# A change to a kernel

A Trainium2 kernel in raw Bass for eight cores. Each change is traced through the code before it is run; then its result is given, and at the end why.

## The inputs

From the reference program:

~~~python
kernel_name = 'mk_seq_preln_d1_jaxref_1024_ff8b7b'
def setup_inputs(seed: int = 0):
    np.random.seed(seed)
    _w = jnp.asarray
    def _L0_attn_setup():
        import jax, jax.numpy as jnp
        import numpy as np
        D = 1024
        key = jax.random.key(seed)
        k0, k1, k2, k3 = jax.random.split(key, 4)
        x = jax.random.normal(k0, (4, 2048, D), dtype=jnp.float32)
        Wk = jax.random.normal(k1, (D, D), dtype=jnp.float32) * 0.02
        Wq = jax.random.normal(k2, (D, D), dtype=jnp.float32) * 0.02
        Wv = jax.random.normal(k3, (D, D), dtype=jnp.float32) * 0.02
        return {'x': x, 'Wk': Wk, 'Wq': Wq, 'Wv': Wv}
    _L0_attn_in = _L0_attn_setup()
    def _L0_ffn_setup():
        import jax, jax.numpy as jnp
        import numpy as np
        B, S, IN, OUT = (4, 8192, 1024, 1024)
        EPS = 1e-06
        def _xla_quantized_matmul(x2d, weight_q, weight_scale):
            amax = jnp.max(jnp.abs(x2d), axis=-1, keepdims=True)
            x_scale = jnp.maximum(amax, EPS) / 127.0
            x_q = jnp.clip(jnp.round(x2d / x_scale), -128, 127).astype(jnp.int8)
            acc = jax.lax.dot_general(x_q, weight_q, (((1,), (1,)), ((), ())), preferred_element_type=jnp.int32)
            return acc.astype(jnp.float32) * x_scale * weight_scale[None, :]
        key = jax.random.key(seed)
        k1, k2, k3, k4 = jax.random.split(key, 4)
        x = jax.random.normal(k1, (B, S, IN), dtype=jnp.float32)
        weight_q = jax.random.randint(k2, (OUT, IN), -128, 128, dtype=jnp.int32).astype(jnp.int8)
        weight_scale = jax.random.uniform(k3, (OUT,), dtype=jnp.float32, minval=0.001, maxval=0.01)
        bias = jax.random.normal(k4, (OUT,), dtype=jnp.float32) * 0.01
        return {'x': x, 'weight_q': weight_q, 'weight_scale': weight_scale, 'bias': bias}
    _L0_ffn_in = _L0_ffn_setup()
    _d = {
        "L0_attn_x": _L0_attn_in["x"],
        "L0_attn_Wk": _L0_attn_in["Wk"],
        "L0_attn_Wq": _L0_attn_in["Wq"],
        "L0_attn_Wv": _L0_attn_in["Wv"],
        "L0_ffn_weight_q": _L0_ffn_in["weight_q"],
        "L0_ffn_weight_scale": _L0_ffn_in["weight_scale"],
        "L0_ffn_bias": _L0_ffn_in["bias"],
    }
    _x0 = _d["L0_attn_x"]
    _d["L0_attn_x"] = jax.random.normal(jax.random.fold_in(jax.random.key(seed), 1), (8, 2048, 1024), dtype=_x0.dtype)
    del _x0
    return _d
~~~

## The kernel

This version passes the check below. Parts that the changes do not touch are left out, as marked.

~~~python
import numpy as np
import ml_dtypes
from contextlib import ExitStack
import concourse.bass as bass
import concourse.mybir as mybir
from concourse.bass_utils import run_bass_kernel_spmd
F32 = mybir.dt.float32
BF16 = mybir.dt.bfloat16
I8 = mybir.dt.int8
AF = mybir.ActivationFunctionType
ALU = mybir.AluOpType
AX = mybir.AxisListType
S, D = 2048, 1024
NT = S // 128
KC = D // 128
C_RND = 12582912.0
NEG_MASK = -1.0e30
LN_EPS = 1e-5
Q_EPS = 1e-6
NQB = 6
NV = 2 * NT
NM = 2 * KC
NQ = 2 * KC
NF = 2 * KC
FPT = 4
NX = 6
NT0 = 4
NTA = 6
ORDER = [t for z in range(NT // 2) for t in (NT - 1 - z, z)]
LAGA = 2
LAG = 4
LATE = NT - LAG - 1
NTP = NT - 2
SEMS = (
    "d_wqt", "d_wsb", "d_bb",
    "d_wv0", "d_wv1", "d_wv2", "d_wv3", "d_wv4", "d_wv5", "d_wv6", "d_wv7", "d_wq0", "d_wq1", "d_wq2", "d_wq3",
    "d_wk0", "d_wk1", "d_wk2", "d_wk3",
    "d_x0", "d_x1", "d_x2", "d_x3", "d_x4", "d_x5",
    "d_xr0", "d_xr1", "d_y0", "d_y1", "d_AT0", "d_AT1", "d_xqT0", "d_xqT1",
    "s_zero", "s_eps", "s_bn", "s_stat", "s_ln", "s_rstd", "s_xn",
    "s_trx", "s_xnT0", "s_xnT", "s_grp", "s_evV", "s_evW", "s_evF0", "s_evF",
    "s_sc", "s_max", "s_bias", "s_exp", "s_lsum", "s_linv",
    "s_av", "s_x1", "s_x1b",
    "s_bn2", "s_stat2", "s_negm2", "s_ln2", "s_rstd2", "s_nmr2", "s_xn1",
# ... lines 45 to 47 left out
def build_nc():
    nc = bass.Bass("TRN2", target_bir_lowering=False,
                   dynamic_dma_scratch_size=8192)
    x_h = nc.dram_tensor("x", [S, D], F32, kind="ExternalInput").ap()
    wqT_h = nc.dram_tensor("wqT", [D, D], F32, kind="ExternalInput").ap()
    wkT_h = nc.dram_tensor("wkT", [D, D], F32, kind="ExternalInput").ap()
    wv_h = nc.dram_tensor("wv", [D, D], F32, kind="ExternalInput").ap()
    wqt_h = nc.dram_tensor("wqt", [D, D], I8, kind="ExternalInput").ap()
    wsb_h = nc.dram_tensor("wsb", [128, D], F32, kind="ExternalInput").ap()
    bb_h = nc.dram_tensor("bb", [128, D], F32, kind="ExternalInput").ap()
    x0_h = nc.dram_tensor("x0", [128, 128 + D], F32, kind="ExternalInput").ap()
    y_h = nc.dram_tensor("y", [S, D], F32, kind="ExternalOutput").ap()
    off = [(nc.sbuf_base + 31) & ~31]
    def at(name, shape, dtype):
        nbytes = int(np.prod(shape[1:])) * mybir.dt.size(dtype)
        nbytes = (nbytes + 31) & ~31
        h = nc.alloc_sbuf_tensor_at(name, shape, dtype, offset=off[0])
        off[0] += nbytes
        return h
# ... lines 67 to 72 left out
    xnT = at("xnT", [128, KC * S], BF16)
    Vt = at("Vt", [128, NT * D], BF16)
    R = off[0]
    wqTs = at("wqT_sb", [128, KC * D], BF16)
    wkTs = at("wkT_sb", [128, KC * D], BF16)
    off[0] = R
    QT = at("QT", [128, KC * S], BF16)
    R = off[0]
    wvs = at("wv_sb", [128, KC * D], BF16)
    off[0] = R
    wqt = at("wqt_sb", [128, KC * D], BF16)
    Wm = at("Wm", [128, KC * D], BF16)
    zeros = Vt[:, NT * D - 128:NT * D]
    x0i = at("x0i", [128, 128 + D], F32)
    R = off[0] - 4 * D
    ident = x0i[:, 0:64].bitcast(BF16)
    mask = x0i[:, 64:128].bitcast(BF16)
    xbuf = [x0i[:, 128:128 + D]] + [at(f"xbuf{i}", [128, D], F32) for i in range(1, NX)]
    xnbuf = [at(f"xnbuf{i}", [128, D], BF16) for i in range(3)]
# ... lines 92 to 106 left out
    psBF = nc.alloc_psum_tensor("psBF", [128, 2048], BF16)
    psF1 = nc.alloc_psum_tensor("psF1", [128, 1024], F32)
    psF2 = nc.alloc_psum_tensor("psF2", [128, 1024], F32)
    psF3 = nc.alloc_psum_tensor("psF3", [128, 1024], F32)
    def psT(par):
        return psBF[:, par * 1024:(par + 1) * 1024]
    def psQ(b):
        t_ = (psF1, psF2, psF3)[b // 2]
        return t_[:, (b % 2) * 512:(b % 2 + 1) * 512]
    psS = (psF1, psF2)
    psMM = psF3
    psFF = psBF[:].bitcast(F32)
# ... lines 119 to 123 left out
    HALVES = [slice(0, 512), slice(512, 1024)]
    LAST = [slice(0, 512), slice(512, 768), slice(768, 1024)]
    def xn1_of(h):
        return xn1[:] if h < NT - 1 else A_sb[0][:].bitcast(F32)
    def xqf_of(h):
        return xqf[:] if h < NT - 1 else A_sb[1][:].bitcast(F32)
    def x1b_of(h):
        return x1b[h % 4] if h < NT - 1 else xr[(NT - 2) % 2]
    def t2_of(j):
        if j in (LATE + 1, NT - 1):
            return AT_sb[1][:].rearrange("p c r -> p (c r)").bitcast(F32)
        return xn1[:] if j == LATE + 2 else t2[:]
    def xqT_of(j):
        return AT_sb[0][:, 0:KC, :] if j == NTP - 1 else xqT[j % 2][:]
    groups = [("v", t, sl) for sl in range(2) for t in range(NT0)]
    groups += [("v", t, sl) for t in range(NT0, NT) for sl in range(2)]
    groups += [("m", ac, sl) for sl in range(2) for ac in range(KC)]
    groups += [("q", c, b4) for b4 in (3, 0, 2, 1) for c in range(KC)]
    def grp_dst(kind, c, b4):
        if kind == "v":
            return Vt[:, c * D + b4 * 512: c * D + (b4 + 1) * 512]
        if kind == "m":
            return Wm[:, c * D + b4 * 512: c * D + (b4 + 1) * 512]
        return QT[:, c * S + b4 * 512: c * S + (b4 + 1) * 512]
    def grp_ops(kind, c, b4, kc):
        if kind == "v":
            return (xnT[:, kc * S + c * 128: kc * S + (c + 1) * 128],
                    wvs[:, (b4 * KC + kc) * 512: (b4 * KC + kc + 1) * 512])
        if kind == "m":
            return (wqTs[:, kc * D + c * 128: kc * D + (c + 1) * 128],
                    wkTs[:, kc * D + b4 * 512: kc * D + (b4 + 1) * 512])
        return (Wm[:, kc * D + c * 128: kc * D + (c + 1) * 128],
                xnT[:, kc * S + b4 * 512: kc * S + (b4 + 1) * 512])
    def halves(i):
        nch = ORDER[i] + 1
        return [(lo, min(lo + 8, nch)) for lo in range(0, nch, 8)]
    def nhalf(i):
        return sum(len(halves(n)) for n in range(i + 1))
    def half_left(i, k):
        for n in range(i - 1, -1, -1):
            if len(halves(n)) > k:
                return nhalf(n - 1) + k + 1
        return 0
    def wide(i):
        return sum(len(halves(n)) == 2 for n in range(i + 1))
    with ExitStack() as ctx:
        e = ctx.enter_context
        sem = {s: e(nc.semaphore(s)) for s in SEMS}
        def wait(eng, name, n):
            if n > 0:
                eng.wait_ge(sem[name], n)
        def wait_x(eng, t):
            eng.wait_ge(sem[f"d_x{t % NX}"], 16 * (t // NX + 1))
        def sync_program(sy):
            sy.dma_start(x0i[:], x0_h).then_inc(sem["d_x0"], 16)
            for t in range(1, NT):
                if t in (4, 5):
                    sy.wait_ge(sem[f"d_wv{(4, 6)[t - 4]}"], 16)
                if t >= NX:
                    sy.wait_ge(sem["s_xn"], t - NX + 1)
                sy.dma_start(xbuf[t % NX][:], x_h[t * 128:(t + 1) * 128, :]).then_inc(
                    sem[f"d_x{t % NX}"], 16)
            sy.wait_ge(sem["d_wk3"], 16)
            sy.dma_start(wsb[:], wsb_h).then_inc(sem["d_wsb"], 16)
            sy.dma_start(bb[:], bb_h).then_inc(sem["d_bb"], 16)
            for it in range(NT + LAG + 1):
                i, r, m, j = it, it - 1, it - LAGA - 1, it - LAG - 1
                if 0 <= r < NT:
                    tr = ORDER[r]
                    if r >= 2:
                        sy.wait_ge(sem["s_x1"], 2 * (r - 1))
                    sy.dma_start(xr[r % 2][:], x_h[tr * 128:(tr + 1) * 128, :]).then_inc(
                        sem[f"d_xr{r % 2}"], 16)
                if 0 <= m < NTP:
                    sy.wait_ge(sem["s_rnd"], m + 1)
                    if m == NTP - 1:
                        sy.wait_ge(sem["s_av"], 2 * (NT - 1))
                    elif m >= 2:
                        sy.wait_ge(sem["s_ffn"], 2 * (m - 1))
                    sy.dma_start_transpose(xqT_of(m), xq[m % 2][:]).then_inc(
                        sem[f"d_xqT{m % 2}"], 16)
                if 0 <= j < NTP:
                    tj = ORDER[j]
                    if j <= LATE:
                        sy.wait_ge(sem["s_out"], j + 1)
                    else:
                        sy.wait_ge(sem["s_outh"], 2 * (j - LATE))
                    sy.dma_start(y_h[tj * 128:(tj + 1) * 128, :], outf[j % 2][:]).then_inc(
                        sem[f"d_y{j % 2}"], 16)
                if i < NT:
                    nch = ORDER[i] + 1
                    sy.wait_ge(sem["s_exp"], nhalf(i))
                    if i >= 2:
                        sy.wait_ge(sem["s_av"], 2 * (i - 1))
                    sy.dma_start_transpose(AT_sb[i % 2][:, 0:nch, :],
                                           A_sb[i % 2][:, 0:nch * 128]).then_inc(
                        sem[f"d_AT{i % 2}"], 16)
            j = NTP
            rows = slice(ORDER[j] * 128, (ORDER[j] + 1) * 128)
            sy.wait_ge(sem["s_outl"], 1)
            sy.dma_start(y_h[rows, HALVES[0]], t2_of(j)[:, HALVES[0]]).then_inc(sem["d_y0"], 16)
            sy.wait_ge(sem["s_outh"], 2 * (NTP - LATE) - 1)
            sy.dma_start(y_h[rows, HALVES[1]], t2_of(j)[:, HALVES[1]]).then_inc(sem["d_y0"], 16)
            j = NT - 1
            rows = slice(ORDER[j] * 128, (ORDER[j] + 1) * 128)
            for n, cols in enumerate(LAST):
                sy.wait_ge(sem["s_outl"], n + 2)
                sy.dma_start(y_h[rows, cols], t2_of(j)[:, cols]).then_inc(sem["d_y1"], 16)
            sy.wait_ge(sem["d_y0"], 16 * (NTP // 2 + 2))
            sy.wait_ge(sem["d_y1"], 16 * (NTP // 2 + len(LAST)))
        def gpsimd_program(g):
            def load_pair(w_sb, w_dram, p, name):
                g.dma_start(
                    w_sb[:, 2 * p * D:(2 * p + 2) * D].rearrange("p (c d) -> p c d", d=D),
                    w_dram[p * 256:(p + 1) * 256, :].rearrange("(c p) d -> p c d", p=128)
                ).then_inc(sem[name], 16)
            for p in range(8):
                g.dma_start(wvs[:, p * D:(p + 1) * D],
                            wv_h[p * 128:(p + 1) * 128, :]).then_inc(sem[f"d_wv{p}"], 16)
            wait_x(g, NT0 + 1)
            for p in range(4):
                load_pair(wqTs, wqT_h, p, f"d_wq{p}")
                load_pair(wkTs, wkT_h, p, f"d_wk{p}")
            g.wait_ge(sem["s_grp"], NV)
            g.dma_start(wqt[:].rearrange("p (c d) -> p c d", d=D),
                        wqt_h.rearrange("(c p) d -> p c d", p=128)).then_inc(sem["d_wqt"], 16)
            g.wait_ge(sem["d_bb"], 16)
            def add_bias(h):
                g.wait_ge(sem["s_x1"], 2 * (h + 1))
                if 4 <= h < NT - 1:
                    g.wait_ge(sem["s_out"], h - 3)
                g.tensor_add(x1b_of(h)[:], x1[h % 2][:], bb[:]).then_inc(sem["s_x1b"], 1)
            def add_out(j):
                g.wait_ge(sem["s_t2"], 2 * (j + 1))
                g.wait_ge(sem["s_x1b"], j + 1)
                if j >= 2:
                    g.wait_ge(sem[f"d_y{j % 2}"], 16 * (j // 2))
                g.tensor_add(outf[j % 2][:], t2_of(j), x1b_of(j)[:]).then_inc(sem["s_out"], 1)
            for i in range(LAGA, NT):
                add_bias(i - LAGA)
                if 0 <= i - LAG < LATE:
                    add_out(i - LAG)
            add_bias(NT - 2)
            add_bias(NT - 1)
            add_out(LATE)
            for j in range(LATE + 1, NTP):
                for sl in range(2):
                    g.wait_ge(sem["s_t2"], 2 * j + sl + 1)
                    g.wait_ge(sem["s_x1b"], j + 1)
                    g.wait_ge(sem[f"d_y{j % 2}"], 16 * (j // 2))
                    g.tensor_add(outf[j % 2][:, HALVES[sl]], t2_of(j)[:, HALVES[sl]],
                                 x1b_of(j)[:, HALVES[sl]]).then_inc(sem["s_outh"], 1)
            j = NTP
            g.wait_ge(sem["s_t2"], 2 * (j + 1))
            g.wait_ge(sem["s_x1b"], j + 1)
            g.tensor_add(t2_of(j)[:, HALVES[1]], t2_of(j)[:, HALVES[1]],
                         x1b_of(j)[:, HALVES[1]]).then_inc(sem["s_outh"], 1)
        def tensor_program(te):
            def transposes(t):
                te.wait_ge(sem["s_xn"], t + 1)
                wait(te, "s_xnT0", min(t - 1, NTA))
                wait(te, "s_xnT", t - 1 - NTA)
                for c in range(KC):
                    ins = te.transpose(psT(t % 2)[:, c * 128:(c + 1) * 128],
                                       xnbuf[t % 3][:, c * 128:(c + 1) * 128], ident)
                ins.then_inc(sem["s_trx"], 1)
            def bank_free(g):
                if g >= NQB:
                    if g - NQB < NV:
                        te.wait_ge(sem["s_evV"], g - NQB + 1)
                    else:
                        te.wait_ge(sem["s_evW"], g - NQB - NV + 1)
            def group(g):
                bank_free(g)
                for kc in range(KC):
                    lhsT, rhs = grp_ops(*groups[g], kc)
                    ins = te.matmul(psQ(g % NQB), lhsT, rhs, start=(kc == 0),
                                    stop=(kc == KC - 1))
                ins.then_inc(sem["s_grp"], 1)
            def six_groups(g0, names):
                for kc in range(KC):
                    if kc % 2 == 0:
                        for name in names:
                            te.wait_ge(sem[f"{name}{kc // 2}"], 16)
                    for g in range(g0, g0 + NQB):
                        if kc == 0:
                            bank_free(g)
                        lhsT, rhs = grp_ops(*groups[g], kc)
                        ins = te.matmul(psQ(g % NQB), lhsT, rhs, start=(kc == 0),
                                        stop=(kc == KC - 1))
                        if kc == KC - 1:
                            ins.then_inc(sem["s_grp"], 1)
            def idle_turns(n):
                for _ in range(n):
                    te.matmul(psQ(NQB - 1)[:, 0:128], zeros, zeros, start=True, stop=True)
            def first_values(sl, q, tiles):
                te.wait_ge(sem[f"d_wv{sl * 4 + q}"], 16)
                for t in tiles:
                    te.wait_ge(sem["s_xnT0"], t + 1)
                    g = sl * NT0 + t
                    if q == 0:
                        bank_free(g)
                    for kc in (2 * q, 2 * q + 1):
                        lhsT, rhs = grp_ops("v", t, sl, kc)
                        ins = te.matmul(psQ(g % NQB), lhsT, rhs, start=(kc == 0),
                                        stop=(kc == KC - 1))
                    if q == 3:
                        ins.then_inc(sem["s_grp"], 1)
            te.wait_ge(sem["s_zero"], 1)
            idle_turns(80)
            transposes(0)
            idle_turns(16)
            first_values(0, 0, (0,))
            idle_turns(12)
            transposes(1)
            idle_turns(15)
            first_values(0, 0, (1,))
            first_values(0, 1, (0, 1))
            idle_turns(4)
            transposes(2)
            first_values(0, 2, (0, 1))
            first_values(0, 3, (0, 1))
            for q in range(4):
                first_values(0, q, (2,))
            transposes(3)
            first_values(1, 0, (0, 1, 2))
            first_values(1, 1, (0, 1, 2))
            for q in range(4):
                first_values(0, q, (3,))
            first_values(1, 0, (3,))
            first_values(1, 1, (3,))
            first_values(1, 2, (0, 1, 2, 3))
            first_values(1, 3, (0, 1))
            transposes(4)
            first_values(1, 3, (2, 3))
            for t in range(NT0, NT):
                if t < NTA:
                    te.wait_ge(sem["s_xnT0"], t + 1)
                else:
                    te.wait_ge(sem["s_xnT"], t + 1 - NTA)
                group(2 * t)
                if t + 1 < NT:
                    transposes(t + 1)
                group(2 * t + 1)
            six_groups(NV, ["d_wq", "d_wk"])
            for g in range(NV + NQB, NV + NM):
                group(g)
            te.wait_ge(sem["s_evW"], NM // 2)
            for g in range(NV + NM, NV + NM + NQ):
                if g == NV + NM + KC // 2:
                    te.wait_ge(sem["s_evW"], NM)
                group(g)
            def late_queries(f):
                if 2 <= f < FPT + 2:
                    te.wait_ge(sem["s_evF0"], f - 1)
                elif f >= 2:
                    te.wait_ge(sem["s_evF"], f - 1 - FPT)
                for kc in range(KC):
                    lhsT, rhs = grp_ops(*groups[NV + NM + NQ + f], kc)
                    ins = te.matmul(psFF[:, (f % 2) * 512:(f % 2 + 1) * 512], lhsT, rhs,
                                    start=(kc == 0), stop=(kc == KC - 1))
                ins.then_inc(sem["s_grp"], 1)
            def scores(i):
                ti = ORDER[i]
                for k, (lo, hi) in enumerate(halves(i)):
                    if i == 0:
                        te.wait_ge(sem["s_evW"], NM + NQ - 2 + 2 * k)
                    wait(te, "s_exp", half_left(i, k))
                    nb = (hi - lo) * 128
                    for kc in range(KC):
# ... lines 394 to 434 left out
            def feed_forward_last(cols):
                te.wait_ge(sem["s_xqT"], 1)
                te.wait_ge(sem["s_xqTl"], 1)
                te.wait_ge(sem["s_t2"], 2 * (LATE + 2))
                for kc in range(KC):
                    ins = te.matmul(psFFN(NT - 1, cols), xqT_of(NT - 1)[:, kc, :],
                                    wqt[:, kc * D + cols.start: kc * D + cols.stop],
                                    start=(kc == 0), stop=(kc == KC - 1))
                ins.then_inc(sem["s_ffn"], 1)
# ... lines 444 to 459 left out
                    te.wait_ge(sem["s_evF"], NF - FPT)
# ... lines 461 to 476 left out
            for cols in LAST:
                feed_forward_last(cols)
        def vector_program(v):
            v.memset(zeros, 0.0).then_inc(sem["s_zero"], 1)
            v.memset(eps[:, 0:1], LN_EPS).then_inc(sem["s_eps"], 1)
            v.memset(eps[:, 2:3], C_RND).then_inc(sem["s_cst"], 1)
            v.memset(eps[:, 3:4], -C_RND).then_inc(sem["s_cst"], 1)
            def stats(t):
                stt = st1[t % 4]
                wait_x(v, t)
                for k in range(2):
                    v.bn_stats(stt[:, 6 * k:6 * k + 6],
                               xbuf[t % NX][:, k * 512:(k + 1) * 512]).then_inc(sem["s_bn"], 1)
                v.wait_ge(sem["s_bn"], 2 * t + 2)
                v.bn_aggr(stt[:, 12:14], stt[:, 0:12]).then_inc(sem["s_stat"], 1)
            def normalize(t):
                stt = st1[t % 4]
                v.wait_ge(sem["s_rstd"], t + 1)
                wait(v, "s_trx", t - 2)
                v.tensor_scalar(xnbuf[t % 3][:], xbuf[t % NX][:], stt[:, 12:13], stt[:, 17:18],
                                ALU.subtract, ALU.mult).then_inc(sem["s_xn"], 1)
            def copy_out(t):
                v.wait_ge(sem["s_trx"], t + 1)
                v.tensor_copy(
                    xnT[:].rearrange("p (c s) -> p c s", s=S)[:, :, t * 128:(t + 1) * 128],
                    psBF[:].rearrange("p (q c u) -> p q c u", q=2, u=128)[:, t % 2]
                ).then_inc(sem["s_xnT"], 1)
            for t in range(NT):
                stats(t)
                if t > NTA:
                    copy_out(t - 1)
                normalize(t)
            copy_out(NT - 1)
            for n, (kind, c, b4) in enumerate(groups[NV:NV + NM + NQ]):
                v.wait_ge(sem["s_grp"], NV + n + 1)
                v.tensor_copy(grp_dst(kind, c, b4), psQ((NV + n) % NQB)).then_inc(sem["s_evW"], 1)
            def row_max(i):
                stt = st3[i % 6]
                hv = halves(i)
                for k, (lo, hi) in enumerate(hv):
                    v.wait_ge(sem["s_sc"], nhalf(i - 1) + k + 1)
                    v.reduce_max(stt[:, k:k + 1], psS[k][:, 0:(hi - lo) * 128],
                                 axis=AX.X).then_inc(sem["s_max"], 1)
                v.wait_ge(sem["s_max"], nhalf(i))
                if len(hv) == 2:
                    v.tensor_scalar(stt[:, 2:3], stt[:, 0:1], stt[:, 1:2], -1.0 / 32.0,
                                    ALU.max, ALU.mult).then_inc(sem["s_bias"], 1)
                else:
                    v.tensor_scalar(stt[:, 2:3], stt[:, 0:1], -1.0 / 32.0, None,
                                    ALU.mult).then_inc(sem["s_bias"], 1)
# ... lines 527 to 589 left out
            def quant_scale(h):
                abs_max(h)
                scales(h)
# ... lines 593 to 602 left out
                v.tensor_add(t2_of(j)[:, cols], t2_of(j)[:, cols],
                             x1b_of(j)[:, cols]).then_inc(sem["s_outl"], 1)
            def copy_queries(f):
                v.wait_ge(sem["s_grp"], NV + NM + NQ + f + 1)
                v.tensor_copy(grp_dst(*groups[NV + NM + NQ + f]),
                              psFF[:, (f % 2) * 512:(f % 2 + 1) * 512]).then_inc(sem["s_evF0"], 1)
            for i in range(NT):
                h, m, j = i - LAGA, i - LAGA - 1, i - LAG
# ... lines 611 to 653 left out
        def scalar_program(s):
            s.wait_ge(sem["s_eps"], 1)
            s.activation(eps[:, 1:2], eps[:, 0:1], AF.Exp)
            def rstd(t):
                stt = st1[t % 4]
                s.wait_ge(sem["s_stat"], t + 1)
                s.activation(stt[:, 16:17], stt[:, 13:14], AF.Ln,
                             bias=eps[:, 0:1]).then_inc(sem["s_ln"], 1)
                s.wait_ge(sem["s_ln"], t + 1)
                s.activation(stt[:, 17:18], stt[:, 16:17], AF.Exp,
                             scale=-0.5).then_inc(sem["s_rstd"], 1)
            def copy_values(gs):
                for g in gs:
                    s.wait_ge(sem["s_grp"], g + 1)
                    s.copy(grp_dst(*groups[g]), psQ(g % NQB)).then_inc(sem["s_evV"], 1)
            def copy_out(t):
                s.wait_ge(sem["s_trx"], t + 1)
                s.copy(xnT[:].rearrange("p (c s) -> p c s", s=S)[:, :, t * 128:(t + 1) * 128],
                       psBF[:].rearrange("p (q c u) -> p q c u", q=2, u=128)[:, t % 2]
                       ).then_inc(sem["s_xnT0"], 1)
            for t in range(NT0):
                rstd(t)
                if t < NT0 - 1:
                    copy_out(t)
            copy_values((0, 1))
            copy_out(NT0 - 1)
            copy_values((2, 3))
            rstd(NT0)
            copy_values((4, 5))
            copy_out(NT0)
            rstd(NT0 + 1)
            copy_values((6, 7))
            copy_out(NT0 + 1)
            rstd(NT0 + 2)
            for t in range(NT0, NT):
                copy_values((2 * t, 2 * t + 1))
                if t + 3 < NT:
                    rstd(t + 3)
            def scale_rows(m):
                s.wait_ge(sem["s_inv"], m + 1)
                wait(s, "s_rnd", m)
                s.activation(xqf_of(m), xn1_of(m), AF.Identity,
                             scale=st3[m % 6][:, 28:29]).then_inc(sem["s_xqf"], 1)
            def scale_round(m):
# ... lines 698 to 700 left out
                if m == NT - 1:
                    s.wait_ge(sem["d_AT1"], 16 * (NT // 2))
                s.activation(xqf_of(m), xn1_of(m), AF.Identity, scale=st3[m % 6][:, 28:29],
                             bias=eps[:, 2:3]).then_inc(sem["s_xqf"], 1)
# ... lines 705 to 717 left out
            def normalize2(h):
# ... lines 719 to 730 left out
                if h < NT - 1:
                    wait(s, "s_xqf", h)
                else:
                    s.wait_ge(sem["d_AT0"], 16 * (NT // 2))
                s.activation(xn1_of(h), x1[h % 2][:], AF.Identity, scale=hst[:, 24:25],
                             bias=hst[:, 25:26]).then_inc(sem["s_xn1"], 1)
            def copy_queries(f):
                s.wait_ge(sem["s_grp"], NV + NM + NQ + f + 1)
                s.copy(grp_dst(*groups[NV + NM + NQ + f]),
                       psFF[:, (f % 2) * 512:(f % 2 + 1) * 512]).then_inc(sem["s_evF"], 1)
            for i in range(NT):
                h, m = i - LAGA, i - LAGA - 1
# ... lines 743 to 768 left out
_NC_CACHE = None
def _get_nc():
    global _NC_CACHE
    if _NC_CACHE is None:
        _NC_CACHE = build_nc()
    return _NC_CACHE
def kernel(L0_attn_x, L0_attn_Wk, L0_attn_Wq, L0_attn_Wv,
           L0_ffn_weight_q, L0_ffn_weight_scale, L0_ffn_bias):
    x = np.ascontiguousarray(np.asarray(L0_attn_x, dtype=np.float32))
    wkT = np.ascontiguousarray(np.asarray(L0_attn_Wk, dtype=np.float32).T)
    wqT = np.ascontiguousarray(np.asarray(L0_attn_Wq, dtype=np.float32).T)
    wv = np.ascontiguousarray(np.asarray(L0_attn_Wv, dtype=np.float32).reshape(
        4, 2, 128, 2, 512).transpose(3, 0, 2, 1, 4).reshape(D, D))
    wqt = np.ascontiguousarray(np.asarray(L0_ffn_weight_q).T)
    wsb = np.ascontiguousarray(np.broadcast_to(
        np.asarray(L0_ffn_weight_scale, dtype=np.float32)[None, :], (128, D)))
    bb = np.ascontiguousarray(np.broadcast_to(
        np.asarray(L0_ffn_bias, dtype=np.float32)[None, :], (128, D)))
    r = np.arange(128)
    mask = np.where(r[:, None] >= r[None, :], 0.0, NEG_MASK).astype(ml_dtypes.bfloat16)
    ident = np.eye(128).astype(ml_dtypes.bfloat16)
    idm = np.ascontiguousarray(np.concatenate([ident, mask], axis=1)).view(np.float32)
    nc = _get_nc()
    in_maps = [dict(x=x[b], x0=np.ascontiguousarray(np.concatenate([idm, x[b, 0:128]], axis=1)),
                    wqT=wqT, wkT=wkT, wv=wv, wqt=wqt,
                    wsb=wsb, bb=bb) for b in range(8)]
    res = run_bass_kernel_spmd(nc, in_maps, core_ids=list(range(8)))
    out = np.stack([np.asarray(res.results[b]["y"]) for b in range(8)], axis=0)
    return out.astype(np.float32)
~~~

## The check

Each version is built for the chip and then run in the instruction-level simulator with its race detector on. The run must end, and the outputs must be finite and agree with the reference within bounds. A version can fail by a data race, a semaphore race, a deadlock, NaN or inf, wrong values, a read of memory that it has not written, or a refusal by the build. The simulator fills memory that was never written with NaN and refuses most reads of bytes that still belong to an earlier tile.

## Change 1, to the kernel above

~~~diff
--- before.py
+++ after.py
@@ -21,11 +21,12 @@
 NV = 2 * NT
 NM = 2 * KC
 NQ = 2 * KC
+NMQ = NM + KC
+NG = NM + NV + NQ
 NF = 2 * KC
 FPT = 4
 NX = 6
 NT0 = 4
-NTA = 6
 ORDER = [t for z in range(NT // 2) for t in (NT - 1 - z, z)]
 LAGA = 2
 LAG = 4
@@ -33,12 +34,13 @@
 NTP = NT - 2
 SEMS = (
     "d_wqt", "d_wsb", "d_bb",
-    "d_wv0", "d_wv1", "d_wv2", "d_wv3", "d_wv4", "d_wv5", "d_wv6", "d_wv7", "d_wq0", "d_wq1", "d_wq2", "d_wq3",
-    "d_wk0", "d_wk1", "d_wk2", "d_wk3",
+    "d_wl0", "d_wl1", "d_wl2", "d_wl3", "d_wl4", "d_wl5", "d_wl6", "d_wl7",
+    "d_wr0", "d_wr1", "d_wr2", "d_wr3",
+    "d_wv0", "d_wv1", "d_wv2", "d_wv3", "d_wv4", "d_wv5", "d_wv6", "d_wv7",
     "d_x0", "d_x1", "d_x2", "d_x3", "d_x4", "d_x5",
-    "d_xr0", "d_xr1", "d_y0", "d_y1", "d_AT0", "d_AT1", "d_xqT0", "d_xqT1",
+    "d_xT0", "d_xT1", "d_xT2", "d_xr0", "d_xr1", "d_y0", "d_y1", "d_AT0", "d_AT1", "d_xqT0", "d_xqT1",
     "s_zero", "s_eps", "s_bn", "s_stat", "s_ln", "s_rstd", "s_xn",
-    "s_trx", "s_xnT0", "s_xnT", "s_grp", "s_evV", "s_evW", "s_evF0", "s_evF",
+    "s_wq", "s_wk", "s_trx", "s_xnTa", "s_xnTd", "s_grp", "s_eva", "s_evd", "s_evF0", "s_evF",
     "s_sc", "s_max", "s_bias", "s_exp", "s_lsum", "s_linv",
     "s_av", "s_x1", "s_x1b",
     "s_bn2", "s_stat2", "s_negm2", "s_ln2", "s_rstd2", "s_nmr2", "s_xn1",
@@ -49,8 +51,8 @@
     nc = bass.Bass("TRN2", target_bir_lowering=False,
                    dynamic_dma_scratch_size=8192)
     x_h = nc.dram_tensor("x", [S, D], F32, kind="ExternalInput").ap()
-    wqT_h = nc.dram_tensor("wqT", [D, D], F32, kind="ExternalInput").ap()
-    wkT_h = nc.dram_tensor("wkT", [D, D], F32, kind="ExternalInput").ap()
+    wl_h = nc.dram_tensor("wl", [D, D + 512], F32, kind="ExternalInput").ap()
+    wr_h = nc.dram_tensor("wr", [D // 2, D], F32, kind="ExternalInput").ap()
     wv_h = nc.dram_tensor("wv", [D, D], F32, kind="ExternalInput").ap()
     wqt_h = nc.dram_tensor("wqt", [D, D], I8, kind="ExternalInput").ap()
     wsb_h = nc.dram_tensor("wsb", [128, D], F32, kind="ExternalInput").ap()
@@ -82,7 +84,12 @@
     off[0] = R
     wqt = at("wqt_sb", [128, KC * D], BF16)
     Wm = at("Wm", [128, KC * D], BF16)
-    zeros = Vt[:, NT * D - 128:NT * D]
+    zeros = at("zeros", [128, 128], BF16)
+    WL = D + 512
+    wlf = [Vt[:].bitcast(F32)[:, p * WL:(p + 1) * WL] for p in range(5)]
+    wlf += [xnT[:].bitcast(F32)[:, p * WL:(p + 1) * WL] for p in range(3)]
+    wrf = [xnT[:].bitcast(F32)[:, 3 * WL + p * D:3 * WL + (p + 1) * D] for p in range(3)]
+    wrf += [wvs[:].bitcast(F32)[:, 0:D]]
     x0i = at("x0i", [128, 128 + D], F32)
     R = off[0] - 4 * D
     ident = x0i[:, 0:64].bitcast(BF16)
@@ -110,9 +117,11 @@
     psF3 = nc.alloc_psum_tensor("psF3", [128, 1024], F32)
     def psT(par):
         return psBF[:, par * 1024:(par + 1) * 1024]
-    def psQ(b):
-        t_ = (psF1, psF2, psF3)[b // 2]
-        return t_[:, (b % 2) * 512:(b % 2 + 1) * 512]
+    def psG(g):
+        b = g if g in (6, 7) else (g + 2) % 6 if g < 6 else g % 6
+        if b >= 6:
+            return psBF[:].bitcast(F32)[:, (b - 6) * 512:(b - 5) * 512]
+        return (psF1, psF2, psF3)[b // 2][:, (b % 2) * 512:(b % 2 + 1) * 512]
     psS = (psF1, psF2)
     psMM = psF3
     psFF = psBF[:].bitcast(F32)
@@ -135,10 +144,13 @@
         return xn1[:] if j == LATE + 2 else t2[:]
     def xqT_of(j):
         return AT_sb[0][:, 0:KC, :] if j == NTP - 1 else xqT[j % 2][:]
-    groups = [("v", t, sl) for sl in range(2) for t in range(NT0)]
-    groups += [("v", t, sl) for t in range(NT0, NT) for sl in range(2)]
-    groups += [("m", ac, sl) for sl in range(2) for ac in range(KC)]
-    groups += [("q", c, b4) for b4 in (3, 0, 2, 1) for c in range(KC)]
+    groups = [("m", ac, sl) for sl in range(2) for ac in range(KC)]
+    groups += [("q", c, 0) for c in range(KC)]
+    groups += [("v", t, sl) for t in range(NT) for sl in range(2)]
+    groups += [("q", c, b4) for b4 in (3, 2, 1) for c in range(KC)]
+    by_act = [g < NM and (g >= KC or g % 2 == 0) or NMQ <= g < NMQ + NV for g in range(NG)]
+    def nev(g):
+        return sum(a == by_act[g] for a in by_act[:g + 1])
     def grp_dst(kind, c, b4):
         if kind == "v":
             return Vt[:, c * D + b4 * 512: c * D + (b4 + 1) * 512]
@@ -174,16 +186,35 @@
                 eng.wait_ge(sem[name], n)
         def wait_x(eng, t):
             eng.wait_ge(sem[f"d_x{t % NX}"], 16 * (t // NX + 1))
+        def n_xT(t):
+            return len(range(t, NT0 - 1, -3))
+        def wait_copied(eng, g):
+            eng.wait_ge(sem["s_eva" if by_act[g] else "s_evd"], nev(g))
         def sync_program(sy):
-            sy.dma_start(x0i[:], x0_h).then_inc(sem["d_x0"], 16)
-            for t in range(1, NT):
-                if t in (4, 5):
-                    sy.wait_ge(sem[f"d_wv{(4, 6)[t - 4]}"], 16)
+            def load_rows(t):
                 if t >= NX:
                     sy.wait_ge(sem["s_xn"], t - NX + 1)
                 sy.dma_start(xbuf[t % NX][:], x_h[t * 128:(t + 1) * 128, :]).then_inc(
                     sem[f"d_x{t % NX}"], 16)
-            sy.wait_ge(sem["d_wk3"], 16)
+            for p in range(8):
+                sy.dma_start(wlf[p], wl_h[p * 128:(p + 1) * 128, :]).then_inc(
+                    sem[f"d_wl{p}"], 16)
+            for p in range(4):
+                sy.dma_start(wrf[p], wr_h[p * 128:(p + 1) * 128, :]).then_inc(
+                    sem[f"d_wr{p}"], 16)
+            sy.dma_start(x0i[:], x0_h).then_inc(sem["d_x0"], 16)
+            for t in range(1, NT0):
+                load_rows(t)
+            sy.wait_ge(sem["d_wv5"], 16)
+            load_rows(NT0)
+            load_rows(NT0 + 1)
+            for t in range(NT0, NT):
+                if t + 2 < NT:
+                    load_rows(t + 2)
+                sy.wait_ge(sem["s_xn"], t + 1)
+                sy.dma_start_transpose(
+                    xnT[:].rearrange("p (c s) -> p c s", s=S)[:, :, t * 128:(t + 1) * 128],
+                    xnbuf[t % 3][:]).then_inc(sem[f"d_xT{t % 3}"], 16)
             sy.dma_start(wsb[:], wsb_h).then_inc(sem["d_wsb"], 16)
             sy.dma_start(bb[:], bb_h).then_inc(sem["d_bb"], 16)
             for it in range(NT + LAG + 1):
@@ -232,19 +263,12 @@
             sy.wait_ge(sem["d_y0"], 16 * (NTP // 2 + 2))
             sy.wait_ge(sem["d_y1"], 16 * (NTP // 2 + len(LAST)))
         def gpsimd_program(g):
-            def load_pair(w_sb, w_dram, p, name):
-                g.dma_start(
-                    w_sb[:, 2 * p * D:(2 * p + 2) * D].rearrange("p (c d) -> p c d", d=D),
-                    w_dram[p * 256:(p + 1) * 256, :].rearrange("(c p) d -> p c d", p=128)
-                ).then_inc(sem[name], 16)
+            wait_x(g, 1)
+            g.wait_ge(sem["s_wk"], 12)
             for p in range(8):
                 g.dma_start(wvs[:, p * D:(p + 1) * D],
                             wv_h[p * 128:(p + 1) * 128, :]).then_inc(sem[f"d_wv{p}"], 16)
-            wait_x(g, NT0 + 1)
-            for p in range(4):
-                load_pair(wqTs, wqT_h, p, f"d_wq{p}")
-                load_pair(wkTs, wkT_h, p, f"d_wk{p}")
-            g.wait_ge(sem["s_grp"], NV)
+            g.wait_ge(sem["s_grp"], NMQ + NV)
             g.dma_start(wqt[:].rearrange("p (c d) -> p c d", d=D),
                         wqt_h.rearrange("(c p) d -> p c d", p=128)).then_inc(sem["d_wqt"], 16)
             g.wait_ge(sem["d_bb"], 16)
@@ -281,97 +305,61 @@
         def tensor_program(te):
             def transposes(t):
                 te.wait_ge(sem["s_xn"], t + 1)
-                wait(te, "s_xnT0", min(t - 1, NTA))
-                wait(te, "s_xnT", t - 1 - NTA)
+                if t < 2:
+                    wait_copied(te, 6 + t)
+                else:
+                    te.wait_ge(sem["s_xnTa"], t - 1)
                 for c in range(KC):
                     ins = te.transpose(psT(t % 2)[:, c * 128:(c + 1) * 128],
                                        xnbuf[t % 3][:, c * 128:(c + 1) * 128], ident)
                 ins.then_inc(sem["s_trx"], 1)
-            def bank_free(g):
-                if g >= NQB:
-                    if g - NQB < NV:
-                        te.wait_ge(sem["s_evV"], g - NQB + 1)
-                    else:
-                        te.wait_ge(sem["s_evW"], g - NQB - NV + 1)
+            def chunks(g, kcs):
+                for kc in kcs:
+                    lhsT, rhs = grp_ops(*groups[g], kc)
+                    ins = te.matmul(psG(g), lhsT, rhs, start=(kc == 0), stop=(kc == KC - 1))
+                if kcs[-1] == KC - 1:
+                    ins.then_inc(sem["s_grp"], 1)
             def group(g):
-                bank_free(g)
-                for kc in range(KC):
-                    lhsT, rhs = grp_ops(*groups[g], kc)
-                    ins = te.matmul(psQ(g % NQB), lhsT, rhs, start=(kc == 0),
-                                    stop=(kc == KC - 1))
-                ins.then_inc(sem["s_grp"], 1)
-            def six_groups(g0, names):
-                for kc in range(KC):
-                    if kc % 2 == 0:
-                        for name in names:
-                            te.wait_ge(sem[f"{name}{kc // 2}"], 16)
-                    for g in range(g0, g0 + NQB):
-                        if kc == 0:
-                            bank_free(g)
-                        lhsT, rhs = grp_ops(*groups[g], kc)
-                        ins = te.matmul(psQ(g % NQB), lhsT, rhs, start=(kc == 0),
-                                        stop=(kc == KC - 1))
-                        if kc == KC - 1:
-                            ins.then_inc(sem["s_grp"], 1)
+                wait_copied(te, g - 6)
+                chunks(g, range(KC))
             def idle_turns(n):
                 for _ in range(n):
-                    te.matmul(psQ(NQB - 1)[:, 0:128], zeros, zeros, start=True, stop=True)
-            def first_values(sl, q, tiles):
-                te.wait_ge(sem[f"d_wv{sl * 4 + q}"], 16)
-                for t in tiles:
-                    te.wait_ge(sem["s_xnT0"], t + 1)
-                    g = sl * NT0 + t
-                    if q == 0:
-                        bank_free(g)
-                    for kc in (2 * q, 2 * q + 1):
-                        lhsT, rhs = grp_ops("v", t, sl, kc)
-                        ins = te.matmul(psQ(g % NQB), lhsT, rhs, start=(kc == 0),
-                                        stop=(kc == KC - 1))
-                    if q == 3:
-                        ins.then_inc(sem["s_grp"], 1)
+                    te.matmul(psG(3)[:, 0:128], zeros[:], zeros[:], start=True, stop=True)
             te.wait_ge(sem["s_zero"], 1)
-            idle_turns(80)
+            idle_turns(70)
+            for kc in range(KC):
+                te.wait_ge(sem["s_wq"], kc + 1)
+                te.wait_ge(sem["s_wk"], kc + 1)
+                for g in range(KC):
+                    chunks(g, (kc,))
+            for kcs in ((0, 1), (2, 3), (4, 5, 6, 7)):
+                te.wait_ge(sem["s_wk"], KC + kcs[-1] // 2 + 1)
+                for g in range(KC, KC + NQB):
+                    if kcs[0] == 0:
+                        wait_copied(te, g - KC)
+                    chunks(g, kcs)
             transposes(0)
-            idle_turns(16)
-            first_values(0, 0, (0,))
-            idle_turns(12)
+            group(NM - 2)
             transposes(1)
-            idle_turns(15)
-            first_values(0, 0, (1,))
-            first_values(0, 1, (0, 1))
-            idle_turns(4)
+            group(NM - 1)
             transposes(2)
-            first_values(0, 2, (0, 1))
-            first_values(0, 3, (0, 1))
-            for q in range(4):
-                first_values(0, q, (2,))
             transposes(3)
-            first_values(1, 0, (0, 1, 2))
-            first_values(1, 1, (0, 1, 2))
-            for q in range(4):
-                first_values(0, q, (3,))
-            first_values(1, 0, (3,))
-            first_values(1, 1, (3,))
-            first_values(1, 2, (0, 1, 2, 3))
-            first_values(1, 3, (0, 1))
-            transposes(4)
-            first_values(1, 3, (2, 3))
-            for t in range(NT0, NT):
-                if t < NTA:
-                    te.wait_ge(sem["s_xnT0"], t + 1)
-                else:
-                    te.wait_ge(sem["s_xnT"], t + 1 - NTA)
-                group(2 * t)
-                if t + 1 < NT:
-                    transposes(t + 1)
-                group(2 * t + 1)
-            six_groups(NV, ["d_wq", "d_wk"])
-            for g in range(NV + NQB, NV + NM):
-                group(g)
-            te.wait_ge(sem["s_evW"], NM // 2)
-            for g in range(NV + NM, NV + NM + NQ):
-                if g == NV + NM + KC // 2:
-                    te.wait_ge(sem["s_evW"], NM)
+            te.wait_ge(sem["s_xnTa"], 3)
+            te.wait_ge(sem["s_xnTd"], 1)
+            for c in range(KC):
+                if c in (0, KC // 2):
+                    wait_copied(te, KC - 1 if c == 0 else NM - 1)
+                    wait_copied(te, KC - 2 if c == 0 else NM - 1)
+                group(NM + c)
+            for t in range(NT):
+                if t >= NT0:
+                    te.wait_ge(sem[f"d_xT{t % 3}"], 16 * n_xT(t))
+                for sl in range(2):
+                    if t == 0:
+                        for p in range(4 * sl, 4 * sl + 4):
+                            te.wait_ge(sem[f"d_wv{p}"], 16)
+                    group(NMQ + 2 * t + sl)
+            for g in range(NMQ + NV, NG):
                 group(g)
             def late_queries(f):
                 if 2 <= f < FPT + 2:
@@ -379,7 +367,7 @@
                 elif f >= 2:
                     te.wait_ge(sem["s_evF"], f - 1 - FPT)
                 for kc in range(KC):
-                    lhsT, rhs = grp_ops(*groups[NV + NM + NQ + f], kc)
+                    lhsT, rhs = grp_ops(*groups[NG + f], kc)
                     ins = te.matmul(psFF[:, (f % 2) * 512:(f % 2 + 1) * 512], lhsT, rhs,
                                     start=(kc == 0), stop=(kc == KC - 1))
                 ins.then_inc(sem["s_grp"], 1)
@@ -387,7 +375,7 @@
                 ti = ORDER[i]
                 for k, (lo, hi) in enumerate(halves(i)):
                     if i == 0:
-                        te.wait_ge(sem["s_evW"], NM + NQ - 2 + 2 * k)
+                        wait_copied(te, NG - 3 + 2 * k)
                     wait(te, "s_exp", half_left(i, k))
                     nb = (hi - lo) * 128
                     for kc in range(KC):
@@ -477,7 +465,7 @@
             for cols in LAST:
                 feed_forward_last(cols)
         def vector_program(v):
-            v.memset(zeros, 0.0).then_inc(sem["s_zero"], 1)
+            v.memset(zeros[:], 0.0).then_inc(sem["s_zero"], 1)
             v.memset(eps[:, 0:1], LN_EPS).then_inc(sem["s_eps"], 1)
             v.memset(eps[:, 2:3], C_RND).then_inc(sem["s_cst"], 1)
             v.memset(eps[:, 3:4], -C_RND).then_inc(sem["s_cst"], 1)
@@ -492,24 +480,48 @@
             def normalize(t):
                 stt = st1[t % 4]
                 v.wait_ge(sem["s_rstd"], t + 1)
-                wait(v, "s_trx", t - 2)
+                if t - 3 < NT0:
+                    wait(v, "s_trx", t - 2)
+                else:
+                    v.wait_ge(sem[f"d_xT{t % 3}"], 16 * n_xT(t - 3))
                 v.tensor_scalar(xnbuf[t % 3][:], xbuf[t % NX][:], stt[:, 12:13], stt[:, 17:18],
                                 ALU.subtract, ALU.mult).then_inc(sem["s_xn"], 1)
-            def copy_out(t):
-                v.wait_ge(sem["s_trx"], t + 1)
+            def copy_groups(gs):
+                for g in gs:
+                    v.wait_ge(sem["s_grp"], g + 1)
+                    v.tensor_copy(grp_dst(*groups[g]), psG(g)).then_inc(sem["s_evd"], 1)
+            def cast_left(p):
+                v.wait_ge(sem[f"d_wl{p}"], 16)
+                v.tensor_copy(wkTs[:, p * D:p * D + 512], wlf[p][:, D:]).then_inc(
+                    sem["s_wk"], 1)
+            def cast_right(p):
+                v.wait_ge(sem[f"d_wr{p}"], 16)
                 v.tensor_copy(
-                    xnT[:].rearrange("p (c s) -> p c s", s=S)[:, :, t * 128:(t + 1) * 128],
-                    psBF[:].rearrange("p (q c u) -> p q c u", q=2, u=128)[:, t % 2]
-                ).then_inc(sem["s_xnT"], 1)
-            for t in range(NT):
-                stats(t)
-                if t > NTA:
-                    copy_out(t - 1)
+                    wkTs[:].rearrange("p (c d) -> p c d", d=D)[:, 2 * p:2 * p + 2, 512:],
+                    wrf[p].rearrange("p (c d) -> p c d", d=512)).then_inc(sem["s_wk"], 1)
+            for p in range(8):
+                cast_left(p)
+            cast_right(0)
+            copy_groups((1, 3, 5, 7))
+            for p in range(1, 4):
+                cast_right(p)
+            stats(0)
+            for t in range(NT0):
+                if t + 1 < NT0:
+                    stats(t + 1)
                 normalize(t)
-            copy_out(NT - 1)
-            for n, (kind, c, b4) in enumerate(groups[NV:NV + NM + NQ]):
-                v.wait_ge(sem["s_grp"], NV + n + 1)
-                v.tensor_copy(grp_dst(kind, c, b4), psQ((NV + n) % NQB)).then_inc(sem["s_evW"], 1)
+            v.wait_ge(sem["s_trx"], NT0)
+            v.tensor_copy(
+                xnT[:].rearrange("p (c s) -> p c s", s=S)[:, :, (NT0 - 1) * 128:NT0 * 128],
+                psBF[:].rearrange("p (q c u) -> p q c u", q=2, u=128)[:, (NT0 - 1) % 2]
+            ).then_inc(sem["s_xnTd"], 1)
+            copy_groups(range(NM, NMQ))
+            stats(NT0)
+            for t in range(NT0, NT):
+                if t + 1 < NT:
+                    stats(t + 1)
+                normalize(t)
+            copy_groups(range(NMQ + NV, NG))
             def row_max(i):
                 stt = st3[i % 6]
                 hv = halves(i)
@@ -603,8 +615,8 @@
                 v.tensor_add(t2_of(j)[:, cols], t2_of(j)[:, cols],
                              x1b_of(j)[:, cols]).then_inc(sem["s_outl"], 1)
             def copy_queries(f):
-                v.wait_ge(sem["s_grp"], NV + NM + NQ + f + 1)
-                v.tensor_copy(grp_dst(*groups[NV + NM + NQ + f]),
+                v.wait_ge(sem["s_grp"], NG + f + 1)
+                v.tensor_copy(grp_dst(*groups[NG + f]),
                               psFF[:, (f % 2) * 512:(f % 2 + 1) * 512]).then_inc(sem["s_evF0"], 1)
             for i in range(NT):
                 h, m, j = i - LAGA, i - LAGA - 1, i - LAG
@@ -662,33 +674,39 @@
                 s.wait_ge(sem["s_ln"], t + 1)
                 s.activation(stt[:, 17:18], stt[:, 16:17], AF.Exp,
                              scale=-0.5).then_inc(sem["s_rstd"], 1)
-            def copy_values(gs):
+            def cast_rows(p):
+                s.wait_ge(sem[f"d_wl{p}"], 16)
+                s.copy(wqTs[:, p * D:(p + 1) * D], wlf[p][:, 0:D]).then_inc(sem["s_wq"], 1)
+            def copy_groups(gs):
                 for g in gs:
                     s.wait_ge(sem["s_grp"], g + 1)
-                    s.copy(grp_dst(*groups[g]), psQ(g % NQB)).then_inc(sem["s_evV"], 1)
+                    s.copy(grp_dst(*groups[g]), psG(g)).then_inc(sem["s_eva"], 1)
             def copy_out(t):
                 s.wait_ge(sem["s_trx"], t + 1)
                 s.copy(xnT[:].rearrange("p (c s) -> p c s", s=S)[:, :, t * 128:(t + 1) * 128],
                        psBF[:].rearrange("p (q c u) -> p q c u", q=2, u=128)[:, t % 2]
-                       ).then_inc(sem["s_xnT0"], 1)
-            for t in range(NT0):
-                rstd(t)
-                if t < NT0 - 1:
-                    copy_out(t)
-            copy_values((0, 1))
-            copy_out(NT0 - 1)
-            copy_values((2, 3))
+                       ).then_inc(sem["s_xnTa"], 1)
+            for p in range(8):
+                cast_rows(p)
+            copy_groups((0, 2, 4, 6, 8, 9))
+            rstd(0)
+            copy_groups((10,))
+            rstd(1)
+            copy_groups((11, 12))
+            rstd(2)
+            copy_groups((13,))
+            copy_out(0)
+            rstd(3)
+            copy_groups((14,))
+            copy_out(1)
+            copy_groups((15,))
+            copy_out(2)
             rstd(NT0)
-            copy_values((4, 5))
-            copy_out(NT0)
             rstd(NT0 + 1)
-            copy_values((6, 7))
-            copy_out(NT0 + 1)
-            rstd(NT0 + 2)
-            for t in range(NT0, NT):
-                copy_values((2 * t, 2 * t + 1))
-                if t + 3 < NT:
-                    rstd(t + 3)
+            for t in range(NT):
+                copy_groups((NMQ + 2 * t, NMQ + 2 * t + 1))
+                if t + NT0 + 2 < NT:
+                    rstd(t + NT0 + 2)
             def scale_rows(m):
                 s.wait_ge(sem["s_inv"], m + 1)
                 wait(s, "s_rnd", m)
@@ -735,8 +753,8 @@
                 s.activation(xn1_of(h), x1[h % 2][:], AF.Identity, scale=hst[:, 24:25],
                              bias=hst[:, 25:26]).then_inc(sem["s_xn1"], 1)
             def copy_queries(f):
-                s.wait_ge(sem["s_grp"], NV + NM + NQ + f + 1)
-                s.copy(grp_dst(*groups[NV + NM + NQ + f]),
+                s.wait_ge(sem["s_grp"], NG + f + 1)
+                s.copy(grp_dst(*groups[NG + f]),
                        psFF[:, (f % 2) * 512:(f % 2 + 1) * 512]).then_inc(sem["s_evF"], 1)
             for i in range(NT):
                 h, m = i - LAGA, i - LAGA - 1
@@ -775,8 +793,11 @@
 def kernel(L0_attn_x, L0_attn_Wk, L0_attn_Wq, L0_attn_Wv,
            L0_ffn_weight_q, L0_ffn_weight_scale, L0_ffn_bias):
     x = np.ascontiguousarray(np.asarray(L0_attn_x, dtype=np.float32))
-    wkT = np.ascontiguousarray(np.asarray(L0_attn_Wk, dtype=np.float32).T)
-    wqT = np.ascontiguousarray(np.asarray(L0_attn_Wq, dtype=np.float32).T)
+    wkT = np.asarray(L0_attn_Wk, dtype=np.float32).T
+    wqT = np.asarray(L0_attn_Wq, dtype=np.float32).T
+    wl = np.ascontiguousarray(np.concatenate([wqT, wkT[:, 0:512]], axis=1))
+    wr = np.ascontiguousarray(wkT[:, 512:].reshape(4, 2, 128, 512).transpose(
+        0, 2, 1, 3).reshape(D // 2, D))
     wv = np.ascontiguousarray(np.asarray(L0_attn_Wv, dtype=np.float32).reshape(
         4, 2, 128, 2, 512).transpose(3, 0, 2, 1, 4).reshape(D, D))
     wqt = np.ascontiguousarray(np.asarray(L0_ffn_weight_q).T)
@@ -790,7 +811,7 @@
     idm = np.ascontiguousarray(np.concatenate([ident, mask], axis=1)).view(np.float32)
     nc = _get_nc()
     in_maps = [dict(x=x[b], x0=np.ascontiguousarray(np.concatenate([idm, x[b, 0:128]], axis=1)),
-                    wqT=wqT, wkT=wkT, wv=wv, wqt=wqt,
+                    wl=wl, wr=wr, wv=wv, wqt=wqt,
                     wsb=wsb, bb=bb) for b in range(8)]
     res = run_bass_kernel_spmd(nc, in_maps, core_ids=list(range(8)))
     out = np.stack([np.asarray(res.results[b]["y"]) for b in range(8)], axis=0)
~~~

### Trace

1. The diff in order.
 - Constants: `NMQ = NM + KC` = 24, `NG` = 16+32+16 = 64; `NTA` goes.
 - SEMS: `d_wl*`, `d_wr*`, `d_xT0..2`, `s_wq`, `s_wk`, `s_xnTa/d`, `s_eva`, `s_evd` replace `d_wq*`, `d_wk*`, `s_xnT0`, `s_xnT`, `s_evV`, `s_evW`.
 - DRAM: `wl` [1024,1536] and `wr` [512,1024] replace `wqT`, `wkT`.
 - SBUF: `zeros` gets its own 256 B; F32 views `wlf`, `wrf` lie over `Vt`, `xnT`, `wvs`.
 - PSUM: `psG(g)` replaces `psQ`; groups 6 and 7 use `psBF`.
 - `groups` reordered: m, q block 0, v, q blocks 3, 2, 1; `by_act`, `nev`, `wait_copied` added.
 - SP: weight loads, x loads, DMA transposes into `xnT`; the `d_wk3` wait goes.
 - GpSimd: `wv` load after `s_wk` 12; `wqt` after `s_grp` 56.
 - PE: new prologue; `scores(0)` waits `wait_copied(te, NG - 3 + 2 * k)`.
 - DVE and ACT: casts, then copies split by `by_act`.
 - Host: packs `wl`, `wr`.

2. Staging extents. `Vt` holds 8192 F32 per partition and five `wlf` take 7680. `xnT` holds 8192: three `wlf` take 4608, three `wrf` reach 7680. `wrf[3]` takes 1024 of the 4096 in `wvs`. Nothing runs out of bounds or overlaps. Source and destination are both F32, so the SP loads do not cast, which the Trainium skill's DMA page reserves for GpSimd.

3. Host packing. `wr` row p*128+r, column c*512+d is `wkT[(2p+c)*128+r, 512+d]`; `cast_right` puts c into chunk 2p+c at 512 onward. `cast_left` fills the first 512. Both match `grp_ops`.

4. Is staging overwritten early? `wvs` is loaded after `g.wait_ge(sem["s_wk"], 12)`, the eight left and four right casts. The first write to `xnT` is ACT's `copy_out(0)` behind `s_trx` 1; PE passed `s_wk` 12 and `s_wq` 8 before `transposes(0)`. `Vt` is first copied after `s_grp` 25. QT overwrites `wqTs`/`wkTs` from group 16, after every m matmul in PE order. Closed.

5. Banks. Groups 0..5 take 2,3,4,5,0,1; 6 and 7 take the two `psBF` banks; 8..13 take 2,3,4,5,0,1. `wait_copied(te, g - KC)` names the same bank's last user. Group 14 has bank 2 and waits on 8; from there g-6 fits g%6. `transposes(0)` and `(1)` wait on copies 6 and 7; `(2)` and `(3)` on `s_xnTa` 1 and 2. `idle_turns` writes bank 5 before group 3 opens it on the same queue. `late_queries(0)` reuses bank 0 after `s_xnTa` 3, bank 1 after `s_xnTd` 1. No collision.

6. Counts. ACT copies 0,2,4,6,8..15,24..55 in that order; DVE copies 1,3,5,7,16..23,56..63. `nev` follows both orders, so `nev(7)` = 4 and `nev(61)` = 4+8+6 = 18.

7. Deadlock in the prologue? Groups 0..7 need only `s_wk` 8. DVE then gives 9, copies 1,3,5,7, gives 10..12. `rstd(0)` follows copy 9 (`s_grp` 10), which needs no x. `copy_out(0)` follows copy 13, `copy_out(1)` copy 14 (issued after `transposes(0)`), `copy_out(2)` copy 15. `normalize(3)` needs `s_trx` 1. On SP, `d_wv5` depends on x tile 1, already issued. Every wait has an earlier producer.

8. DMA transposes. Tiles 4, 7, 10, 13 use `d_xT1`; `n_xT(7)` = 2. Tile 7 is issued after `normalize(7)`, which waited 16 on `d_xT1`, so two never share the semaphore in flight. Tile 15 is the fourth on `d_xT0`: 6, 9, 12, 15, value 64. Starts step 256 B, meeting 32-byte alignment. All transposes issue from SP, one stream. `xnbuf` reuse: t=4..6 wait `s_trx`, later ones `d_xT`. Statistics slots: `stats(t+1)` follows `normalize(t-3)` on DVE, and between them `stats(t)` waits on `s_bn` for its own `bn_stats`, issued after that `normalize`. PE waits every tile's `d_xT` before the v groups, so block 3 also has its `xnT`.

9. First q groups. Columns below 512 of `Wm` come from groups 0..7; `wait_copied` 7 and 6 cover DVE and ACT. At c=4, `wait_copied(15)` covers the rest. `xnT` tiles 0..3 are covered by `s_xnTa` 3 and `s_xnTd` 1.

10. Does `scores(0)` have its inputs? `ORDER[0]` = 15, rows 1920..2047, in query block 3. The old list `(3, 0, 2, 1)` made block 3 groups 48..55 and block 0 groups 56..63. The old wait `NM + NQ - 2` = 30 meant groups 32..61 copied: all of block 3. Only banks for block 0 remained, so waiting for 61 was enough at k=0.

11. In the new list block 0 is 16..23 and block 3 is `groups` 56..63, c = 0..7. At k=0 the wait is `wait_copied(te, 61)`, `s_evd` ≥ 18: c = 0..5 are in QT. Groups 62 and 63, writing `QT[:, 6*S+1536:...]` and `QT[:, 7*S+1536:...]`, may still be in DVE's copy. PE finished those matmuls, but the PSUM-to-QT copy is DVE's.

12. Can another wait close it? `wait(te, "s_exp", half_left(0, 0))` waits 0, so nothing. `group(63)` waited only on copy 57. The matmul lines of `scores` are left out; the printed header `for kc in range(KC):` and the `late_queries` naming make QT the query operand over all eight chunks, with kc = 6 and 7 at k=0. Those lines are unchanged by the diff, so they cannot name the new `s_evd`. The k=1 wait on 63 is after k=0's matmuls. Some left-out call order ahead of `scores(0)` could supply an indirect wait; none is printed.

13. Timing would probably hide it: six chunks of wide matmuls precede kc=6, while two 512-column copies remain. Order by duration is not order by semaphore.

14. Remainder. The removed `d_wk3` wait before `wsb` is replaced by `s_xn` 16; the placement of `wsb` is left out, so nothing follows. `zeros` adds 256 B; the total cannot be formed.

15. Weighing. Staging, banks, counts, transposes and progress close. The standing fault is PE reading QT chunks 6 and 7 of block 3 against DVE writes from groups 62 and 63, since reordering the queries removed the slack behind the 61 count. The expected first failure is a data race on QT in `scores(0)`, k=0.

Verdict before the run: it fails with a data race (chance of passing: 8 in 100).

### Result

The version failed with a data race.

~~~text
RaceCondition: Single-core race (core 0)
READ(QT_62) without proper synchronization with prior op WRITE(QT_62) which is DVE instruction #100, but this READ is only synchronized with DVE instructions through #99.
Prior Instruction I-2535 : DVE TensorCopy out=[dt.bfloat16@QT_62_set+13824:[[16384, 128], [1, 512]]] in=[dt.float32@psF2_set:[[1024, 128], [1, 512]]]  update:S[s_evd]++1
Current Instruction I-1182 :  PE Matmult out=[dt.float32@psF1_set:[[1024, 128], [1, 512]]] in=[dt.bfloat16@xnT_58_set+12288:[[16384, 128], [1, 512]], dt.bfloat16@QT_62_set+14208:[[16384, 128], [1, 128]]] start_tensor_calc=False stop_tensor_calc=False tile_size=(128, 128) tile_position=(0, 0) 
~~~

## Trying a fix

Step 11 found it: element 13824 is 6*2048+1536, so I-2535, DVE instruction #100, is the copy of group 62. The PE read at 14208 is its tile 15. The wait for copy 61 reaches only #99. Copy 63, feeding kc = 7, must be awaited too.

~~~diff
--- before.py
+++ after.py
@@ -376,5 +376,5 @@
                 for k, (lo, hi) in enumerate(halves(i)):
                     if i == 0:
-                        wait_copied(te, NG - 3 + 2 * k)
+                        wait_copied(te, NG - 1)
                     wait(te, "s_exp", half_left(i, k))
                     nb = (hi - lo) * 128
~~~

`wait_copied(te, NG - 1)` is `s_evd` at 20, which covers all eight block 3 chunks before kc = 0 of k = 0, and the score banks as well. PE issued group 63 earlier and DVE copies 56 to 63 in order behind `s_grp`, so no cycle arises. No buffer, count or order changes. The remaining risk is a later fault in left-out attention code, hidden by the first stop; the printed waits on V, query block 0 and the transposes look complete. Chance of passing: 87 in 100.

The patched version passed the check.

The run confirms that waiting for all copies closes the reported read; the patched version was not run on a chip. The patch cures the fault. The forecast's "No buffer, count or order changes" holds for the increments, but the count awaited at k = 0 rises from 18 to 20. Given up is the overlap of the first six chunks with copies 62 and 63; waiting inside `for kc in range(KC):` would keep it, though its body is left out.

## Why change 1 failed

The deciding rule is in the Trainium skill's architecture page: engines run in parallel and synchronize only through semaphores. PE order ahead of `scores(0)` therefore says nothing of those DVE copies that PE has not waited for.

In the passing kernel, order `(3, 0, 2, 1)` protected these lines: `s_evW` ≥ 30 covered all of block 3, and the two copies still outstanding belonged to block 0. A chip could thus read stale `QT`; not run.

The trace in hindsight. The verdict before the run was right. Steps 10 and 11 decided it and hold, and the passing run of the patched version, which changes only that wait, bears them out. Two side remarks are loose: step 7 says groups 0 to 7 need only `s_wk` 8, though the same loop also waits `s_wq` up to 8, and step 5 gives both `psBF` banks to `late_queries(0)`, though the second is first used at f = 1. Step 12 rested on the left-out matmul lines of `scores` and on an unprinted call order; the message settles both. Step 13's "Timing would probably hide it" is a guess on durations that the race report does not test. The space doubt of step 14 is settled in so far as the version was built and reached the simulator.

To carry over. When a change reorders a list whose items are awaited by a count short of the end, work out which items the count now leaves out and whether any reader behind that wait needs them; a wait that frees a PSUM bank need not cover the SBUF data copied from later banks.
